# A change to a kernel

A Trainium2 kernel in raw Bass. Each change is traced through the code before it is run; then its result is given, and at the end why.

## The kernel

This version passes the check below. Lines that stand in the diff are not repeated here, as marked.

~~~python
import concourse.bass as bass
from concourse import mybir
from contextlib import ExitStack
TABLES = 39
def build_tower(nc, dense_t, ids, tables, w1_fwd, w1_rev, b1, w2_t, b2, w_top1, b_top1, w_top2,
                b_top2, w_top3, y_out):
    F32, F32R, I32 = mybir.dt.float32, mybir.dt.float32r, mybir.dt.int32
    ALU = mybir.AluOpType
    ACT = mybir.ActivationFunctionType
    AX = mybir.AxisListType.X
    P = 128
    BATCH, FIELDS = ids.shape
    D = tables[0].shape[1]
    S = b1.shape[0]
    BLOCKS = BATCH // P
    TILES = 4
    STEPS_PER_BLOCK = D // TILES
# ... lines 18 to 42 stand in the diff
    DENSE = dense_t.shape[0]
    ctx = ExitStack()
    with ctx:
        def sb(name, shape, dt=F32):
            return ctx.enter_context(nc.sbuf_tensor(name, shape, dt))
        def pb(name, shape):
            return ctx.enter_context(nc.psum_tensor(name, shape, F32))
        def sem(name):
            return ctx.enter_context(nc.semaphore(name))
        ids_sb = sb("ids_sb", [P, BLOCKS * FIELDS], I32)
# ... lines 53 to 60 stand in the diff
        w1r = sb("w1r", [KR, KT, S])
        w1s = sb("w1s", [KR, KT, S])
        w2 = sb("w2", [S, FIELDS * S])
        w2_hi = sb("w2_hi", [S, FIELDS * S], F32R)
        w2_lo = sb("w2_lo", [S, FIELDS * S], F32R)
        b1c = sb("b1c", [S, 1])
        b2r = sb("b2r", [P, S])
# ... lines 68 to 77 stand in the diff
        p1_t = sb("p1_t", [S, BATCH])
        p2_n = sb("p2_n", [P, BLOCKS, S])
        p2_t = sb("p2_t", [S, BATCH])
        dense = sb("dense", [DENSE, BATCH])
        wt1 = sb("wt1", [P, 2, HID1])
        wt1_dense = sb("wt1_dense", [DENSE, HID1])
        wt2 = sb("wt2", [P, C1, HID2])
        wt3 = sb("wt3", [P, C2])
        bt1 = sb("bt1", [P, C1])
        bt2 = sb("bt2", [P, C2])
        hid1 = sb("hid1", [P, C1, BATCH])
        hid2 = sb("hid2", [P, C2, BATCH])
# ... lines 90 to 96 stand in the diff
        w2_in = sem("w2_in")
        bias_in = sem("bias_in")
        mlp_in = sem("mlp_in")
        ones_set = sem("ones_set")
        ident_set = sem("ident_set")
        ids_staged = sem("ids_staged")
        rows_in = sem("rows_in")
        x0_ready = sem("x0_ready")
# ... lines 105 to 113 stand in the diff
        lo_done = sem("lo_done")
        p1_done = sem("p1_done")
        ya_full = sem("ya_full")
        yv_full = sem("yv_full")
        prod_done = sem("prod_done")
        added = sem("added")
        macs = sem("macs")
# ... lines 121 to 126 stand in the diff
        p2t_set = sem("p2t_set")
        h1_full = sem("h1_full")
        h1_set = sem("h1_set")
        h2_full = sem("h2_full")
        h2_set = sem("h2_set")
        y_full = sem("y_full")
        y_set = sem("y_set")
        y_stored = sem("y_stored")
        def x0_scalar(i, q, m):
            return x0[:, bass.ds(i * STEP_X0 + (m * TILES + q), 1)]
        def w2_cols(w, g, n):
            return w[:, GM * g * S:(GM * g + n) * S]
        block = ctx.enter_context(nc.Block())
        @block.sync
# ... lines 141 to 147 stand in the diff
                             src[0:full, :].rearrange("(t p) s -> p t s", p=KR)).then_inc(w1_in, 16)
# ... lines 149 to 154 stand in the diff
            sp.dma_start(wt2[:], w_top2.rearrange("(k p) n -> p k n", p=P)).then_inc(mlp_in, 16)
# ... lines 156 to 161 stand in the diff
        @block.gpsimd
        def _(pool):
            def stage_ids(blk):
                nc.gpsimd.tensor_copy(ids_blk[:], ids_sb[:, bass.ds(blk * FIELDS, FIELDS)]).then_inc(ids_staged, 1)
                pool.wait_ge(ids_staged, blk + 1)
            def gather(fields):
                for f in fields:
                    nc.gpsimd.indirect_dma_start(
                        out=rows[:, f * D:(f + 1) * D], out_offset=None, in_=tables[f],
# ... lines 171 to 198 stand in the diff
                    pool.wait_ge(x0_ready, (blk + 1) * STEPS_PER_BLOCK)
                    stage_ids(blk + 1)
                for k in range(STEPS_PER_BLOCK):
                    for q in range(TILES):
                        add_tile(blk * STEPS_PER_BLOCK + k, q)
                        if gathers and k < GATHER_STEPS:
                            f = (k * TILES + q) * per_tile
                            gather(range(min(f, FIELDS), min(f + per_tile, FIELDS)))
                    if gathers and k == GATHER_STEPS - 1:
                        spread_x0(blk + 1)
            pool.wait_ge(ids_in, 16)
            stage_ids(0)
            gather(range(FIELDS))
            nc.gpsimd.memset(ones[:], 1.0).then_inc(ones_set, 1)
            pool.wait_ge(ones_set, 1)
            nc.gpsimd.affine_select(out=ident[:], in_=ones[:], compare_op=ALU.is_equal, fill=0.0, base=0,
                                    pattern=[[-1, P]], channel_multiplier=1).then_inc(ident_set, 1)
            spread_x0(0)
            block_of_steps(0, True)
# ... lines 218 to 264 stand in the diff
                out = bank[:, 0:n * S]
                hi, lo = x1_hi[:, q * P:(q + 1) * P], x1_lo[:, q * P:(q + 1) * P]
                nc.tensor.matmul(out, hi, w2_cols(w2_hi, g, n), start=True, stop=False)
                nc.tensor.matmul(out, hi, w2_cols(w2_lo, g, n), start=False, stop=False)
                nc.tensor.matmul(out, lo, w2_cols(w2_hi, g, n), start=False, stop=True).then_inc(full, 1)
            def step(i, last):
                for q in range(TILES):
                    if q == 0:
                        pe.wait_ge(lo_done, i * 2 + 1)
                    if q == TILES - 1:
# ... lines 275 to 290 stand in the diff
            with nc.tensor.Fori(1, STEPS - 1) as i:
                step(i, False)
            step(STEPS - 1, True)
# ... lines 294 to 327 stand in the diff
                    act.wait_ge(lo_done, i * 2)
                    act.wait_ge(p1_done, i)
                nc.scalar.activation(x1[:], x1_ps[:], ACT.Relu, bias=b1c[:, 0:1]).then_inc(x1_done, 1)
            def split_hi(i, part):
                cols = slice(0, NS - P) if part == 0 else slice(NS - P, NS)
                act.wait_ge(x1_done, i + 1)
                if not (isinstance(i, int) and i == 0):
                    act.wait_ge(ya_full, i * (TILES * NA) - (NA if part == 0 else 0))
                nc.scalar.copy(x1_hi[:, cols], x1[:, cols]).then_inc(hi_done, 1)
            def products(i, q, k):
# ... lines 338 to 373 stand in the diff
            step(0, False)
            with nc.scalar.Fori(1, STEPS - 1) as i:
# ... lines 376 to 405 stand in the diff
                nc.vector.tensor_tensor(x1_lo[:, cols], x1[:, cols], x1_hi[:, cols], ALU.subtract).then_inc(lo_done, 1)
            def sum_x1(i):
                dve.wait_ge(x1_done, i + 1)
                nc.vector.tensor_reduce(p1[:, bass.ds(i * P, P)], x1[:].rearrange("s (q b) -> s b q", b=P),
                                        AX, ALU.add).then_inc(p1_done, 1)
            def mac_group(i, q, k):
                g, n = V_GROUPS[k]
                tile = i * TILES + q
# ... lines 414 to 420 stand in the diff
                    if op == 0:
                        nc.vector.scalar_tensor_tensor(out=half, in0=y, scalar=x, in1=b2r[:], op0=ALU.mult,
                                                       op1=ALU.add).then_inc(macs, 1)
                    elif op == 1:
                        nc.vector.tensor_scalar(half, y, x, None, ALU.mult).then_inc(macs, 1)
                    else:
                        dve.wait_ge(macs, tile * V_OPS + (op - 1))
                        nc.vector.scalar_tensor_tensor(out=half, in0=y, scalar=x, in1=half, op0=ALU.mult,
# ... lines 429 to 451 stand in the diff
                    else:
                        dve.wait_ge(p2_done, tile)
                        nc.vector.scalar_tensor_tensor(out=out, in0=total[:], scalar=0.0, in1=out, op0=ALU.max,
# ... lines 455 to 472 stand in the diff
            dve.wait_ge(w1_in, 16 * 4)
            nc.vector.tensor_tensor(w1s[:, 0:KT - 1, :], w1f[:, 0:KT - 1, :], w1r[:, 0:KT - 1, :],
                                    ALU.add).then_inc(w1_fold, 1)
            dve.wait_ge(w1_fold, 1)
            nc.vector.tensor_copy(w1s[0:FIELDS, 0, :], w1f[0:FIELDS, 0, :])
            nc.vector.tensor_tensor(w1s[0:k_rows[-1], KT - 1, :], w1f[0:k_rows[-1], KT - 1, :],
                                    w1r[0:k_rows[-1], KT - 1, :], ALU.add).then_inc(w1_fold, 1)
# ... lines 480 to 494 stand in the diff
                                    p1[:].rearrange("s (k j b) -> s k b j", k=BLOCKS, b=P),
                                    AX, ALU.add).then_inc(p_sums, 1)
            dve.wait_ge(p2_done, STEPS * TILES)
            nc.vector.tensor_reduce(p2_n[:], p2[:].rearrange("p (k j s) -> p k s j", k=BLOCKS, s=S),
                                    AX, ALU.add).then_inc(p_sums, 1)
def kernel(**inputs):
    import numpy as np
    import concourse.bacc as bacc
    from concourse import mybir as mb
    from concourse.bass_utils import run_bass_kernel_spmd
    fields = TABLES
    shifts = (fields + 1) // 2
    m = np.tile(np.arange(fields), shifts)
    far = (m + np.repeat(np.arange(shifts), fields)) % fields
    w1 = np.asarray(inputs["L0_rec_W1"])
    def columns(a):
        return np.asarray(a).reshape(-1, 128).T
    arrays = {
        "dense_t": np.asarray(inputs["dense_ctx"]).T,
        "ids": inputs["ids"],
        **{f"tbl_{f}": inputs[f"tbl_{f}"] for f in range(fields)},
        "w1_fwd": w1[:, m, far].T,
        "w1_rev": w1[:, far, m].T,
        "b1": inputs["L0_rec_b1"],
        "w2_t": np.asarray(inputs["L0_rec_W2"]).transpose(1, 2, 0).reshape(128, -1),
        "b2": inputs["L0_rec_b2"],
        "w_top1": inputs["W_top1"], "b_top1": columns(inputs["b_top1"]),
        "w_top2": inputs["W_top2"], "b_top2": columns(inputs["b_top2"]),
        "w_top3": columns(inputs["W_top3"]),
    }
    arrays = {k: np.ascontiguousarray(a) for k, a in arrays.items()}
    batch = arrays["ids"].shape[0]
    nc = bacc.Bacc("TRN2", target_bir_lowering=False, num_devices=1)
    aps = {k: nc.dram_tensor(k, a.shape, mb.dt.from_np(a.dtype), kind="ExternalInput").ap() for k, a in arrays.items()}
    tables = [aps.pop(f"tbl_{f}") for f in range(fields)]
    y_out = nc.dram_tensor("y_out", (batch, 1), mb.dt.float32, kind="ExternalOutput").ap()
    build_tower(nc, tables=tables, y_out=y_out, **aps)
    result = run_bass_kernel_spmd(nc, [arrays], core_ids=[0])
    return result.results[0]["y_out"]
~~~

## The check

Each version is built for the chip and then run in the instruction-level simulator with its race detector on. The run must end, and the outputs must be finite and agree with the reference within bounds. A version can fail by a data race, a semaphore race, a deadlock, NaN or inf, wrong values, a read of memory that it has not written, or a refusal by the build. The simulator fills memory that was never written with NaN and refuses most reads of bytes that still belong to an earlier tile.

## Change 1, to the kernel above

~~~diff
--- before.py
+++ after.py
@@ -18,25 +18,34 @@
     STEPS = BLOCKS * STEPS_PER_BLOCK
     SHIFTS = (FIELDS + 1) // 2
     PAIRS = FIELDS * SHIFTS
-    KT = -(-PAIRS // P)
-    KR = 112
+    KS = P // FIELDS
+    KR = KS * FIELDS
+    KT = -(-SHIFTS // KS)
     k_rows = [min(KR, PAIRS - KR * t) for t in range(KT)]
     WIDE = FIELDS + SHIFTS - 1
-    STEP_X0 = WIDE * TILES
-    FD = FIELDS * TILES
+    STEP_X0 = FIELDS * TILES
     NS = TILES * P
+    PAIR = 2
     GM = 4
-    groups = [(g, min(GM, FIELDS - GM * g)) for g in range(-(-FIELDS // GM))]
-    NG = len(groups)
-    V_GROUPS, A_GROUPS = groups[0::2], groups[1::2]
+    KINDS = "AVAVAAVAAV"
+    NG = len(KINDS)
+    groups = [(g, min(GM, FIELDS - GM * g)) for g in range(NG)]
+    V_GROUPS = [x for x in groups if KINDS[x[0]] == "V"]
+    A_GROUPS = [x for x in groups if KINDS[x[0]] == "A"]
     NV, NA = len(V_GROUPS), len(A_GROUPS)
     V_OPS = sum(n for _, n in V_GROUPS)
-    ADDS = NA - 1
-    V_RING, A_RING = 2, 4
-    PROD_RING = 4
-    assert (TILES * NV) % V_RING == 0 and (TILES * NA) % A_RING == 0 and (TILES * NA) % PROD_RING == 0
-    Z_CHUNKS = 5
-    ZS = SHIFTS // Z_CHUNKS
+    ADDS = NA - 2
+    V_RING, A_RING = 4, 3
+    assert (TILES * NV) % V_RING == 0 and (TILES * NA) % A_RING == 0
+    assert GM * NG >= FIELDS and all(n == GM for _, n in A_GROUPS)
+    T_AT = 1
+    X0T_AT = 3
+    PAIRS_AT = [17 + 2 * t for t in range(KT)]
+    L1_AT = [19 + 2 * t for t in range(KT)]
+    RELU_AT = L1_AT[-1] + 2
+    LO_AT = RELU_AT + 2
+    P1_AT = 11
+    FINISH_AT = [1, 3, 4, 6, 8]
     GATHER_STEPS = 3
     HID1, HID2 = w_top1.shape[1], w_top2.shape[1]
     C1, C2 = HID1 // P, HID2 // P
@@ -53,8 +62,12 @@
         ids_blk = sb("ids_blk", [P, FIELDS], I32)
         rows = sb("rows", [P, FIELDS * D])
         x0 = sb("x0", [P, STEPS * STEP_X0])
-        pairs = sb("pairs", [P, PAIRS * TILES])
-        pairs_t = sb("pairs_t", [KR, KT, NS])
+        x0_step = sb("x0_step", [P, STEP_X0])
+        x0_t = sb("x0_t", [PAIR * FIELDS, TILES // PAIR, P])
+        scratch = nc.dram_tensor("x0_scratch", (WIDE, NS), F32, kind="Internal").ap()
+        near = sb("near", [KR, NS])
+        far = sb("far", [KR, KT, NS])
+        pairs = sb("pairs", [KR, KT, NS])
         ident = sb("ident", [P, P])
         ones = sb("ones", [P, P])
         w1f = sb("w1f", [KR, KT, S])
@@ -68,10 +81,10 @@
         x1 = sb("x1", [S, NS])
         x1_hi = sb("x1_hi", [S, NS], F32R)
         x1_lo = sb("x1_lo", [S, NS], F32R)
-        prod = sb("prod", [P, PROD_RING, GM * S])
+        prod = sb("prod", [P, NA, GM * S])
         psum_g = sb("psum_g", [P, 2, GM * S])
         acc = sb("acc", [P, 2, 2 * S])
-        fold = sb("fold", [P, 2 * S])
+        fold = sb("fold", [P, GM * S])
         total = sb("total", [P, S])
         p1 = sb("p1", [S, STEPS * P])
         p2 = sb("p2", [P, STEPS * S])
@@ -90,7 +103,6 @@
         y_sb = sb("y_sb", [1, BATCH])
         yv = [pb(f"yv{i}", [P, GM * S]) for i in range(V_RING)]
         ya = [pb(f"ya{i}", [P, GM * S]) for i in range(A_RING)]
-        pt = pb("pt", [P, NS])
         x1_ps = pb("x1_ps", [P, NS])
         ids_in = sem("ids_in")
         w1_in = sem("w1_in")
@@ -105,9 +117,12 @@
         w1_fold = sem("w1_fold")
         w2_hi_set = sem("w2_hi_set")
         w2_lo_set = sem("w2_lo_set")
+        x0_staged = sem("x0_staged")
+        x0t_full = sem("x0t_full")
+        x0t_set = sem("x0t_set")
+        scratch_in = sem("scratch_in")
+        factors_in = sem("factors_in")
         pairs_done = sem("pairs_done")
-        pt_full = sem("pt_full")
-        pt_read = sem("pt_read")
         l1_done = sem("l1_done")
         x1_done = sem("x1_done")
         hi_done = sem("hi_done")
@@ -121,6 +136,7 @@
         fold_a = sem("fold_a")
         fold_b = sem("fold_b")
         fold_c = sem("fold_c")
+        fold_d = sem("fold_d")
         p2_done = sem("p2_done")
         p_sums = sem("p_sums")
         p2t_full = sem("p2t_full")
@@ -141,7 +157,6 @@
         def _(sp):
             sp.dma_start(ids_sb[:].rearrange("p (k f) -> p k f", f=FIELDS),
                          ids.rearrange("(k p) f -> p k f", p=P)).then_inc(ids_in, 16)
-            sp.dma_start(w2[:], w2_t).then_inc(w2_in, 16)
             full = KR * (KT - 1)
             for dst, src in ((w1f, w1_fwd), (w1r, w1_rev)):
                 sp.dma_start(dst[:, 0:KT - 1, :],
@@ -149,6 +164,7 @@
                 sp.dma_start(dst[0:k_rows[-1], KT - 1, :], src[full:PAIRS, :]).then_inc(w1_in, 16)
             sp.dma_start(b1c[:], b1.rearrange("(s a) -> s a", a=1)).then_inc(bias_in, 16)
             sp.dma_start(b2r[:], b2.partition_broadcast(P)).then_inc(bias_in, 16)
+            sp.dma_start(w2[:], w2_t).then_inc(w2_in, 16)
             sp.dma_start(dense[:], dense_t).then_inc(mlp_in, 16)
             sp.dma_start(wt1[:], w_top1[0:2 * P, :].rearrange("(k p) n -> p k n", p=P)).then_inc(mlp_in, 16)
             sp.dma_start(wt1_dense[:], w_top1[2 * P:2 * P + DENSE, :]).then_inc(mlp_in, 16)
@@ -156,6 +172,25 @@
             sp.dma_start(wt3[:], w_top3).then_inc(mlp_in, 16)
             sp.dma_start(bt1[:], b_top1).then_inc(mlp_in, 16)
             sp.dma_start(bt2[:], b_top2).then_inc(mlp_in, 16)
+            def spread_factors(i):
+                if not (isinstance(i, int) and i == 0):
+                    sp.wait_ge(pairs_done, i * KT)
+                sp.wait_ge(x0t_set, i + 1)
+                for r in range(PAIR):
+                    to = scratch.rearrange("f (j r b) -> f j r b", r=PAIR, b=P)[:, :, r, :]
+                    of = x0_t[r * FIELDS:(r + 1) * FIELDS]
+                    sp.dma_start(to[0:FIELDS], of).then_inc(scratch_in, 16)
+                    sp.dma_start(to[FIELDS:WIDE], of[0:WIDE - FIELDS]).then_inc(scratch_in, 16)
+                sp.wait_ge(scratch_in, (i + 1) * (32 * PAIR))
+                for j in range(KS):
+                    part = slice(j * FIELDS, (j + 1) * FIELDS)
+                    n = len(range(j, SHIFTS, KS))
+                    src = bass.AP(scratch.tensor, j * NS, [[NS, FIELDS], [KS * NS, n], [1, NS]])
+                    sp.dma_start(near[part, :], scratch[0:FIELDS, :]).then_inc(factors_in, 16)
+                    sp.dma_start(far[part, 0:n, :], src).then_inc(factors_in, 16)
+            spread_factors(0)
+            with nc.sync.Fori(1, STEPS) as i:
+                spread_factors(i)
             sp.wait_ge(y_set, 1)
             sp.dma_start(y_out.rearrange("b a -> a b"), y_sb[:]).then_inc(y_stored, 16)
             sp.wait_ge(y_stored, 16)
@@ -171,28 +206,24 @@
                         in_offset=bass.IndirectOffsetOnAxis(ap=ids_blk[:, f:f + 1], axis=0)).then_inc(rows_in, 16)
             def spread_x0(blk):
                 pool.wait_ge(rows_in, (blk + 1) * (16 * FIELDS))
-                src = rows[:].rearrange("p (f k t) -> p k f t", k=STEPS_PER_BLOCK, t=TILES)
                 n = STEPS_PER_BLOCK * STEP_X0
-                dst = x0[:, bass.ds(blk * n, n)].rearrange("p (k f t) -> p k f t", k=STEPS_PER_BLOCK, t=TILES)
-                for k in range(STEPS_PER_BLOCK):
-                    nc.gpsimd.tensor_copy(dst[:, k, 0:FIELDS], src[:, k])
-                    last = nc.gpsimd.tensor_copy(dst[:, k, FIELDS:WIDE], src[:, k, 0:WIDE - FIELDS])
-                last.then_inc(x0_ready, STEPS_PER_BLOCK)
+                nc.gpsimd.tensor_copy(
+                    x0[:, bass.ds(blk * n, n)].rearrange("p (k f t) -> p k f t", k=STEPS_PER_BLOCK, t=TILES),
+                    rows[:].rearrange("p (f k t) -> p k f t", k=STEPS_PER_BLOCK, t=TILES)
+                ).then_inc(x0_ready, STEPS_PER_BLOCK)
             def add_tile(i, q):
                 tile = i * TILES + q
+                out = psum_g[:, q % 2, :]
                 for j in range(ADDS):
-                    n = A_GROUPS[j + 1][1] * S
-                    slot = (q * NA + j + 1) % PROD_RING
-                    out = psum_g[:, q % 2, 0:n]
                     pool.wait_ge(prod_done, tile * NA + (j + 2))
                     if j == 0:
                         if not (isinstance(i, int) and i == 0 and q < 2):
                             pool.wait_ge(fold_a, tile - 1)
-                        before = prod[:, (q * NA) % PROD_RING, 0:n]
+                        before = prod[:, 0, :]
                     else:
                         pool.wait_ge(added, tile * ADDS + j)
                         before = out
-                    nc.gpsimd.tensor_tensor(out, before, prod[:, slot, 0:n], ALU.add).then_inc(added, 1)
+                    nc.gpsimd.tensor_tensor(out, before, prod[:, j + 1, :], ALU.add).then_inc(added, 1)
             def block_of_steps(blk, gathers):
                 per_tile = -(-FIELDS // (GATHER_STEPS * TILES))
                 if gathers:
@@ -218,47 +249,37 @@
             with nc.gpsimd.Fori(1, BLOCKS - 1) as blk:
                 block_of_steps(blk, True)
             block_of_steps(BLOCKS - 1, False)
-        def pt_at(t):
-            return 2 * t + 1
-        def l1_at(t):
-            return 2 * t + 4
-        def next_step_work(q, g):
-            pos = (q - 1) * NG + g
-            if q in (1, 2):
-                return [("pt", t) for t in range(KT) if pt_at(t) == pos] + \
-                       [("l1", t) for t in range(KT) if l1_at(t) == pos]
-            return []
         @block.tensor
         def _(pe):
-            def transpose_pairs(i, t):
-                pe.wait_ge(pairs_done, (i + 1) * Z_CHUNKS)
-                if not (isinstance(i, int) and i == 0 and t == 0):
-                    pe.wait_ge(pt_read, i * KT + t)
+            def transpose_x0(i):
+                pe.wait_ge(x0_staged, i + 1)
+                if not (isinstance(i, int) and i == 0):
+                    pe.wait_ge(x1_done, i)
+                n = PAIR * FIELDS
+                for j in range(TILES // PAIR):
+                    last = nc.tensor.transpose(x1_ps[0:n, j * P:(j + 1) * P], x0_step[:, j * n:(j + 1) * n], ident[:])
+                last.then_inc(x0t_full, 1)
+            def layer1(i, t):
+                pe.wait_ge(pairs_done, i * KT + (t + 1))
+                if t == 0:
+                    pe.wait_ge(x0t_set, i + 1)
                 n = k_rows[t]
-                src = pairs[:].rearrange("p (k t) -> p t k", t=TILES)
-                for q in range(TILES):
-                    last = nc.tensor.transpose(pt[0:n, q * P:(q + 1) * P], src[:, q, KR * t:KR * t + n], ident[:])
-                last.then_inc(pt_full, 1)
-            def layer1(i, t):
-                pe.wait_ge(pt_read, i * KT + (t + 1))
-                if t == 0 and not (isinstance(i, int) and i == 0):
-                    pe.wait_ge(x1_done, i)
-                n = k_rows[t]
-                last = nc.tensor.matmul(x1_ps[:], w1s[0:n, t, :], pairs_t[0:n, t, :],
+                last = nc.tensor.matmul(x1_ps[:], w1s[0:n, t, :], pairs[0:n, t, :],
                                         start=(t == 0), stop=(t == KT - 1))
                 if t == KT - 1:
                     last.then_inc(l1_done, 1)
             def layer2(i, q, g, n):
                 tile = i * TILES + q
-                k = g // 2
                 static = isinstance(i, int)
-                if g % 2 == 0:
+                if KINDS[g] == "V":
+                    k = V_GROUPS.index((g, n))
                     if not (static and tile * NV + k < V_RING):
                         back = k - V_RING
                         done = sum(m for _, m in V_GROUPS[:back % NV + 1]) + (back // NV) * V_OPS
                         pe.wait_ge(macs, tile * V_OPS + done)
                     bank, full = yv[(q * NV + k) % V_RING], yv_full
                 else:
+                    k = A_GROUPS.index((g, n))
                     if not (static and tile * NA + k < A_RING):
                         pe.wait_ge(prod_done, tile * NA + (k - A_RING + 1))
                     bank, full = ya[(q * NA + k) % A_RING], ya_full
@@ -275,16 +296,16 @@
                         pe.wait_ge(lo_done, i * 2 + 2)
                     for g, n in groups:
                         layer2(i, q, g, n)
-                        for kind, t in ([] if last else next_step_work(q, g)):
-                            (transpose_pairs if kind == "pt" else layer1)(i + 1, t)
+                        at = q * NG + g
+                        if not last and at == T_AT:
+                            transpose_x0(i + 1)
+                        if not last and at in L1_AT:
+                            layer1(i + 1, L1_AT.index(at))
             pe.wait_ge(ident_set, 1)
+            transpose_x0(0)
+            pe.wait_ge(w1_fold, 2)
             for t in range(KT):
-                transpose_pairs(0, t)
-                if t == 0:
-                    pe.wait_ge(w1_fold, 2)
-                if t > 0:
-                    layer1(0, t - 1)
-            layer1(0, KT - 1)
+                layer1(0, t)
             pe.wait_ge(w2_hi_set, 1)
             pe.wait_ge(w2_lo_set, 1)
             step(0, False)
@@ -294,34 +315,40 @@
             pe.wait_ge(mlp_in, 16 * 7)
             pe.wait_ge(p_sums, 2)
             for k in range(BLOCKS):
-                last = nc.tensor.transpose(pt[:, k * P:(k + 1) * P], p2_n[:, k, :], ident[:])
+                last = nc.tensor.transpose(x1_ps[:, k * P:(k + 1) * P], p2_n[:, k, :], ident[:])
             last.then_inc(p2t_full, 1)
             for c in range(C1):
                 cols = slice(c * P, (c + 1) * P)
-                nc.tensor.matmul(ya[c][:], wt1[:, 0, cols], p1_t[:], start=True, stop=False)
-                nc.tensor.matmul(ya[c][:], wt1_dense[:, cols], dense[:], start=False, stop=False)
+                nc.tensor.matmul(yv[c][:], wt1[:, 0, cols], p1_t[:], start=True, stop=False)
+                nc.tensor.matmul(yv[c][:], wt1_dense[:, cols], dense[:], start=False, stop=False)
                 pe.wait_ge(p2t_set, 1)
-                nc.tensor.matmul(ya[c][:], wt1[:, 1, cols], p2_t[:], start=False, stop=True).then_inc(h1_full, 1)
+                nc.tensor.matmul(yv[c][:], wt1[:, 1, cols], p2_t[:], start=False, stop=True).then_inc(h1_full, 1)
             for k in range(C1):
                 pe.wait_ge(h1_set, k + 1)
                 for c in range(C2):
-                    last = nc.tensor.matmul(yv[c][:], wt2[:, k, c * P:(c + 1) * P], hid1[:, k, :],
+                    last = nc.tensor.matmul(ya[c][:], wt2[:, k, c * P:(c + 1) * P], hid1[:, k, :],
                                             start=(k == 0), stop=(k == C1 - 1))
                     if k == C1 - 1:
                         last.then_inc(h2_full, 1)
             for k in range(C2):
                 pe.wait_ge(h2_set, k + 1)
-                last = nc.tensor.matmul(x1_ps[0:1, :], wt3[:, k:k + 1], hid2[:, k, :],
+                last = nc.tensor.matmul(ya[C2][0:1, :], wt3[:, k:k + 1], hid2[:, k, :],
                                         start=(k == 0), stop=(k == C2 - 1))
             last.then_inc(y_full, 1)
         @block.scalar
         def _(act):
-            def copy_pairs(i, t):
-                act.wait_ge(pt_full, i * KT + (t + 1))
-                if t == 0 and not (isinstance(i, int) and i == 0):
-                    act.wait_ge(l1_done, i)
-                n = k_rows[t]
-                nc.scalar.copy(pairs_t[0:n, t, :], pt[0:n, :]).then_inc(pt_read, 1)
+            def stage_x0(i):
+                act.wait_ge(x0_ready, i + 1)
+                if not (isinstance(i, int) and i == 0):
+                    act.wait_ge(x0t_full, i)
+                nc.scalar.copy(x0_step[:].rearrange("p (t f) -> p f t", t=TILES),
+                               x0[:, bass.ds(i * STEP_X0, STEP_X0)].rearrange("p (f t) -> p f t", t=TILES)
+                               ).then_inc(x0_staged, 1)
+            def copy_x0t(i):
+                act.wait_ge(x0t_full, i + 1)
+                if not (isinstance(i, int) and i == 0):
+                    act.wait_ge(scratch_in, i * (32 * PAIR))
+                nc.scalar.copy(x0_t[:].rearrange("p j b -> p (j b)"), x1_ps[0:PAIR * FIELDS, 0:TILES // PAIR * P]).then_inc(x0t_set, 1)
             def relu_x1(i):
                 act.wait_ge(l1_done, i + 1)
                 if not (isinstance(i, int) and i == 0):
@@ -338,36 +365,36 @@
                 g, n = A_GROUPS[k]
                 tile = i * TILES + q
                 act.wait_ge(ya_full, tile * NA + (k + 1))
-                if not (isinstance(i, int) and tile * NA + k < PROD_RING):
-                    back = k - PROD_RING
-                    act.wait_ge(added, tile * ADDS + ((back // NA) * ADDS + max(back % NA, 1)))
+                if not (isinstance(i, int) and tile == 0):
+                    if k <= ADDS:
+                        act.wait_ge(added, (tile - 1) * ADDS + max(k, 1))
+                    else:
+                        act.wait_ge(fold_a, tile)
                 bank = ya[(q * NA + k) % A_RING]
-                slot = (q * NA + k) % PROD_RING
                 for j in range(n):
-                    last = nc.scalar.activation(prod[:, slot, j * S:(j + 1) * S], bank[:, j * S:(j + 1) * S],
+                    last = nc.scalar.activation(prod[:, k, j * S:(j + 1) * S], bank[:, j * S:(j + 1) * S],
                                                 ACT.Copy, scale=x0_scalar(i, q, GM * g + j))
                 last.then_inc(prod_done, 1)
             def step(i, last):
-                act.wait_ge(x0_ready, i + 1)
+                if not last:
+                    stage_x0(i + 1)
                 for q in range(TILES):
-                    for g, _n in groups:
-                        if g % 2:
-                            products(i, q, g // 2)
-                        if not last:
-                            for kind, t in next_step_work(q, g):
-                                if kind == "pt":
-                                    copy_pairs(i + 1, t)
-                            if (q, g) == (2, 7):
-                                relu_x1(i + 1)
-                            if (q, g) == (3, 1):
-                                split_hi(i + 1, 0)
-                            if (q, g) == (3, NG - 1):
-                                split_hi(i + 1, 1)
+                    for g, n in groups:
+                        if KINDS[g] == "A":
+                            products(i, q, A_GROUPS.index((g, n)))
+                        at = q * NG + g
+                        if not last and at == X0T_AT:
+                            copy_x0t(i + 1)
+                        if not last and at == RELU_AT:
+                            relu_x1(i + 1)
+                            split_hi(i + 1, 0)
+                if not last:
+                    split_hi(i + 1, 1)
+            stage_x0(0)
+            copy_x0t(0)
             act.wait_ge(w2_in, 16)
             nc.scalar.copy(w2_hi[:], w2[:]).then_inc(w2_hi_set, 1)
             act.wait_ge(bias_in, 32)
-            for t in range(KT):
-                copy_pairs(0, t)
             relu_x1(0)
             split_hi(0, 0)
             split_hi(0, 1)
@@ -376,30 +403,26 @@
                 step(i, False)
             step(STEPS - 1, True)
             act.wait_ge(p2t_full, 1)
-            nc.scalar.copy(p2_t[:], pt[:]).then_inc(p2t_set, 1)
+            nc.scalar.copy(p2_t[:], x1_ps[:]).then_inc(p2t_set, 1)
             act.wait_ge(mlp_in, 16 * 7)
             for c in range(C1):
                 act.wait_ge(h1_full, c + 1)
-                nc.scalar.activation(hid1[:, c, :], ya[c][:], ACT.Relu, bias=bt1[:, c:c + 1]).then_inc(h1_set, 1)
+                nc.scalar.activation(hid1[:, c, :], yv[c][:], ACT.Relu, bias=bt1[:, c:c + 1]).then_inc(h1_set, 1)
             for c in range(C2):
                 act.wait_ge(h2_full, c + 1)
-                nc.scalar.activation(hid2[:, c, :], yv[c][:], ACT.Relu, bias=bt2[:, c:c + 1]).then_inc(h2_set, 1)
+                nc.scalar.activation(hid2[:, c, :], ya[c][:], ACT.Relu, bias=bt2[:, c:c + 1]).then_inc(h2_set, 1)
             act.wait_ge(y_full, 1)
-            nc.scalar.copy(y_sb[:], x1_ps[0:1, :]).then_inc(y_set, 1)
+            nc.scalar.copy(y_sb[:], ya[C2][0:1, :]).then_inc(y_set, 1)
         @block.vector
         def _(dve):
-            def multiply_pairs(i, c):
-                if c == 0:
-                    dve.wait_ge(x0_ready, i + 1)
+            def multiply_pairs(i, t):
+                if t == 0:
+                    dve.wait_ge(factors_in, i * (32 * KS) + 32 * KS)
                     if not (isinstance(i, int) and i == 0):
-                        dve.wait_ge(pt_full, i * KT)
-                near = x0[:, bass.ds(i * STEP_X0, FD)]
-                far = x0[:, bass.ds(i * STEP_X0 + c * ZS * TILES, FD)]
-                part = list(near.ap[0])
-                near = bass.AP(near.tensor, near.offset, [part, [0, ZS], [1, FD]])
-                far = bass.AP(far.tensor, far.offset, [part, [TILES, ZS], [1, FD]])
-                out = pairs[:, c * ZS * FD:(c + 1) * ZS * FD].rearrange("p (z f) -> p z f", z=ZS)
-                nc.vector.tensor_tensor(out, near, far, ALU.mult).then_inc(pairs_done, 1)
+                        dve.wait_ge(l1_done, i)
+                n = k_rows[t]
+                nc.vector.tensor_tensor(pairs[0:n, t, :], near[0:n, :], far[0:n, t, :],
+                                        ALU.mult).then_inc(pairs_done, 1)
             def split_lo(i, part):
                 cols = slice(0, NS - P) if part == 0 else slice(NS - P, NS)
                 dve.wait_ge(hi_done, i * 2 + (part + 1))
@@ -414,7 +437,7 @@
                 dve.wait_ge(yv_full, tile * NV + (k + 1))
                 bank = yv[(q * NV + k) % V_RING]
                 for j in range(n):
-                    op = GM * k + j
+                    op = sum(m for _, m in V_GROUPS[:k]) + j
                     half = acc[:, q % 2, (op % 2) * S:(op % 2 + 1) * S]
                     y = bank[:, j * S:(j + 1) * S]
                     x = x0_scalar(i, q, GM * g + j)
@@ -429,23 +452,27 @@
                                                        op1=ALU.add).then_inc(macs, 1)
             def finish_tile(i, q, part):
                 tile = i * TILES + q
+                begun = isinstance(i, int) and tile == 0
                 if part == 0:
                     dve.wait_ge(added, (tile + 1) * ADDS)
-                    if not (isinstance(i, int) and tile == 0):
-                        dve.wait_ge(fold_c, tile)
-                    g = psum_g[:, q % 2, :]
-                    nc.vector.tensor_tensor(fold[:], g[:, 0:2 * S], g[:, 2 * S:4 * S], ALU.add).then_inc(fold_a, 1)
+                    dve.wait_ge(prod_done, (tile + 1) * NA)
+                    if not begun:
+                        dve.wait_ge(fold_d, tile)
+                    nc.vector.tensor_tensor(fold[:], psum_g[:, q % 2, :], prod[:, NA - 1, :], ALU.add).then_inc(fold_a, 1)
                 if part == 1:
                     dve.wait_ge(fold_a, tile + 1)
-                    dve.wait_ge(macs, (tile + 1) * V_OPS)
-                    nc.vector.tensor_tensor(fold[:], fold[:], acc[:, q % 2, :], ALU.add).then_inc(fold_b, 1)
+                    nc.vector.tensor_tensor(fold[:, 0:2 * S], fold[:, 0:2 * S], fold[:, 2 * S:4 * S], ALU.add).then_inc(fold_b, 1)
                 if part == 2:
                     dve.wait_ge(fold_b, tile + 1)
-                    if not (isinstance(i, int) and tile == 0):
-                        dve.wait_ge(p2_done, tile)
-                    nc.vector.tensor_tensor(total[:], fold[:, 0:S], fold[:, S:2 * S], ALU.add).then_inc(fold_c, 1)
+                    dve.wait_ge(macs, (tile + 1) * V_OPS)
+                    nc.vector.tensor_tensor(fold[:, 0:2 * S], fold[:, 0:2 * S], acc[:, q % 2, :], ALU.add).then_inc(fold_c, 1)
                 if part == 3:
                     dve.wait_ge(fold_c, tile + 1)
+                    if not begun:
+                        dve.wait_ge(p2_done, tile)
+                    nc.vector.tensor_tensor(total[:], fold[:, 0:S], fold[:, S:2 * S], ALU.add).then_inc(fold_d, 1)
+                if part == 4:
+                    dve.wait_ge(fold_d, tile + 1)
                     out = p2[:, bass.ds(i * S, S)]
                     if q == 0:
                         nc.vector.tensor_scalar(out, total[:], 0.0, None, ALU.max).then_inc(p2_done, 1)
@@ -455,18 +482,21 @@
                                                        op1=ALU.add).then_inc(p2_done, 1)
             def step(i, first, last):
                 for q in range(TILES):
-                    for k in range(NV):
-                        mac_group(i, q, k)
-                        if k >= 1:
+                    for g, n in groups:
+                        if KINDS[g] == "V":
+                            mac_group(i, q, V_GROUPS.index((g, n)))
+                        at = q * NG + g
+                        if g in FINISH_AT:
+                            part = FINISH_AT.index(g)
                             if q > 0:
-                                finish_tile(i, q - 1, k - 1)
+                                finish_tile(i, q - 1, part)
                             elif not first:
-                                finish_tile(i - 1, TILES - 1, k - 1)
-                        if q == 0 and not last:
-                            multiply_pairs(i + 1, k)
-                        if (q, k) == (1, 0):
+                                finish_tile(i - 1, TILES - 1, part)
+                        if at == P1_AT:
                             sum_x1(i)
-                        if (q, k) == (3, 1) and not last:
+                        if not last and at in PAIRS_AT:
+                            multiply_pairs(i + 1, PAIRS_AT.index(at))
+                        if not last and at == LO_AT:
                             split_lo(i + 1, 0)
                 if not last:
                     split_lo(i + 1, 1)
@@ -480,15 +510,15 @@
             dve.wait_ge(w2_hi_set, 1)
             nc.vector.tensor_tensor(w2_lo[:], w2[:], w2_hi[:], ALU.subtract).then_inc(w2_lo_set, 1)
             dve.wait_ge(bias_in, 32)
-            for c in range(Z_CHUNKS):
-                multiply_pairs(0, c)
+            for t in range(KT):
+                multiply_pairs(0, t)
             split_lo(0, 0)
             split_lo(0, 1)
             step(0, True, False)
             with nc.vector.Fori(1, STEPS - 1) as i:
                 step(i, False, False)
             step(STEPS - 1, False, True)
-            for part in range(4):
+            for part in range(len(FINISH_AT)):
                 finish_tile(STEPS - 1, TILES - 1, part)
             dve.wait_ge(p1_done, STEPS)
             nc.vector.tensor_reduce(p1_t[:].rearrange("s (k b) -> s k b", b=P),
~~~

### Trace

1. Hunks, in order.
- Constants: KS=3, KR=117, KT=7, STEP_X0=156. `KINDS = "AVAVAAVAAV"` replaces strict alternation. NA=6, NV=4, V_OPS=15, ADDS=4, V_RING=4, A_RING=3.
- Buffers: adds `x0_step`, `x0_t`, DRAM `scratch`, `near`, `far`, and reshapes `pairs`; `prod` gets 6 slots, `fold` 512 columns; `pt` goes.
- Semaphores: `x0_staged`, `x0t_full`, `x0t_set`, `scratch_in`, `factors_in`, `fold_d` in; `pt_full`, `pt_read` out.
- sync: `w2` load later; new `spread_factors` loop.
- gpsimd: one copy per block into `x0`; `add_tile` uses fixed slots.
- tensor: `transpose_x0` into `x1_ps`, `layer1` from `pairs`, `layer2` by kind, tail banks swapped.
- scalar: `stage_x0`, `copy_x0t`, new `products` waits, new positions for `relu_x1` and `split_hi`.
- vector: `multiply_pairs` on near/far, five-part `finish_tile`, new positions.

2. Space. PSUM: 4 + 3 + 1 = 8 banks of 2 KiB, which fits exactly. SBUF: pair buffers go from 26816 to 32368 bytes, `prod` +4096, `fold` +1024, `x0` shrinks by 304 bytes per step. D and the hidden widths are not printed, so no total can be formed; at 32 steps the net growth is 944 bytes, at 16 it is 5808.

3. Does the pair order match w1? Row j*39+m of tile t should be shift 3t+j. `near[part]` holds fields 0..38. `src` has offset j*NS and steps NS, 3*NS, so it holds field row m+j+3t. For j=1, t=6, m=38 that is row 57, the last of WIDE=58. For j=2, n=6, so `far[78:117, 6]` is unwritten, but `k_rows[6]` = 780-702 = 78 stops before it. The order matches, and no unwritten byte is read.

4. Does scratch hold the right values? `x0_step` column is t*39+f. The transpose of columns j*78.. gives row r*39+f for t=2j+r, and `to` is column (2j+r)*128+b. Rows 39..57 take `of[0:19]`. Correct. The partition starts at 39 and 78 belong only to DMAs; the compute operands start at 0.

5. DMA ordering. Per step `scratch_in` rises 4*16=64, matching `32 * PAIR`; `factors_in` rises 6*16=96, matching `32 * KS`. Sync waits for the whole 64 before reading scratch, as the Trainium skill's DMA page demands for a dependent DMA. For step 1, `sp.wait_ge(pairs_done, 7)` follows vector's wait on `factors_in` >= 96, so scratch, near and far are all free. `copy_x0t(1)` waits `scratch_in` >= 64 before overwriting `x0_t`. Each count is reached before the next batch can be issued, so no wait has two ways to be met.

6. `x1_ps` now has two roles. `transpose_x0(i+1)` waits `x1_done` >= i+1, so relu i has read it. `layer1(i+1, 0)` waits `x0t_set` >= i+2, so the copy has read it. It then starts with start=True over the full bank. `relu_x1` waits `l1_done`. Closed.

7. `pairs` overwrite: `multiply_pairs(i+1, 0)` waits `l1_done` >= i+1, given after the last layer1 matmul of step i. Closed. Vector no longer waits `x0_ready`, but `factors_in` depends on `x0t_set`, `x0t_full`, `x0_staged` and so on `x0_ready`.

8. Rings. For V with k=0, back=-4 and done=4-15=-11, so `macs` >= (tile-1)*15+4: the bank's old group is consumed. With k=3, done=0, giving tile*15. For A, `prod_done` >= tile*6+k-2 covers the group three earlier. `prod` slot k<=4 waits on add max(k,1) of the previous tile; slot 5 waits `fold_a` >= tile, and its reader is part 0. `psum_g` waits `fold_a` >= tile-1, two tiles back. All fit.

9. Can the engines wait in a circle? In step i, tensor does the transpose after position 1 and scalar copies it at 3. Vector multiplies t at 17+2t, tensor does layer1 t at 19+2t, ending at 31; scalar relus at 33; vector splits at 35. Each consumer is at a later position than its producer. `stage_x0` at the start of a block's last step needs the next block's spread, which gpsimd does at k=2; with four or more steps a block that is earlier. No cycle appears.

10. `split_hi` is not altered, but its meaning rests on group order. It writes `x1_hi[:, cols]` after `act.wait_ge(ya_full, i * (TILES * NA) - (NA if part == 0 else 0))`. Who reads these bytes? `layer2` through `hi = x1_hi[:, q*P:(q+1)*P]`, for every group, V as well as A. Before the change group 9 was odd and therefore A, so the last `ya_full` of a tile followed its last matmuls. Now `KINDS[9]` is "V": the last A group of a tile is 8, and group 9 signals only `yv_full`.

11. Part 0, run for step 1: it is called in step 0 at position 33 and writes columns 0..383, read by tiles 0 to 2. The stated wait is `ya_full` >= 18, which is group 8 of tile 2. But scalar has already done the products of tile 3 groups 0 and 2, so `ya_full` >= 20. The tensor page says matmuls complete in program order, so group 9 of tile 2 is finished. This half is safe.

12. Part 1, run for step 1: it is called at the end of step 0 and writes columns 384..511. The wait is `ya_full` >= 24, met by the third matmul of group 8, tile 3. Tensor then issues group 9 of tile 3: three matmuls, all reading `x1_hi[:, 384:512]` or `x1_lo` there. Does another scalar wait cover them? Products k=5 wait `ya_full` 24 and `fold_a` 3; part 1 waits `x1_done` >= 2, which follows layer1 at position 31, before group 9. Scalar never waits on `yv_full`, nor on the `macs` of that group. No semaphore chain leads from those reads to the scalar write. It recurs at the end of every step but the last.

13. Is `x1_lo` exposed likewise? `split_lo(i+1, 1)` comes after vector's `mac_group` for group 9, which waits `yv_full` 16 in step 0. Ordered.

14. Remaining: `fold` chains through `fold_a` to `fold_d`; the `acc` half is read in part 2 before vector writes it again two tiles on. Tail: `ya[C2]` needs C2<=2, which the old `yv[c]` already forced, and `yv[c]` has four banks. No fault there.

15. Weighing: values and counts agree, and no cycle is found. The fault is the write-after-read on `x1_hi` columns 384..511 between scalar's `split_hi(i+1, 1)` and tensor's group 9 of tile 3. Scalar's four products may hide it in time, but no wait orders it, so the race detector should report it at the end of step 0. The unprinted SBUF total is a lesser risk. Forecast: a data race.

Verdict before the run: it fails with a data race (chance of passing: 6 in 100).

### Result

The version failed with a data race.

~~~text
RaceCondition: Single-core race (core 0)
WRITE(x1_hi) without proper synchronization with prior op READ(x1_hi) which is PE instruction #137, but this WRITE is only synchronized with PE instructions through #135.
Prior Instruction I-1612 :  PE Matmult out=[dt.float32@yv3_set:[[512, 128], [1, 384]]] in=[dt.float32r@w2_lo_set+4608:[[4992, 128], [1, 384]], dt.float32r@x1_hi_set+384:[[512, 128], [1, 128]]] start_tensor_calc=False stop_tensor_calc=False tile_size=(128, 128) tile_position=(0, 0) 
Current Instruction I-2284 : ACT TensorCopy wait:S[ya_full]>=24 out=[dt.float32r@x1_hi_set+384:[[512, 128], [1, 128]]] in=[dt.float32@x1_set+384:[[512, 128], [1, 128]]]  update:S[hi_done]++1
~~~

## Trying a fix

Step 12 found this fault. The message's write is `split_hi(i+1, 1)` on `x1_hi`, waiting `ya_full` >= 24 and covering PE through #135; #137 is group 9's read into `yv3`. The wait should count `yv_full`, the semaphore of each tile's last group.

~~~diff
--- before.py
+++ after.py
@@ -360,5 +360,5 @@
                 act.wait_ge(x1_done, i + 1)
                 if not (isinstance(i, int) and i == 0):
-                    act.wait_ge(ya_full, i * (TILES * NA) - (NA if part == 0 else 0))
+                    act.wait_ge(yv_full, i * (TILES * NV) - (NV if part == 0 else 0))
                 nc.scalar.copy(x1_hi[:, cols], x1[:, cols]).then_inc(hi_done, 1)
             def products(i, q, k):
~~~

Part 1 for step 1 now waits `yv_full` >= 16, signalled by tile 3's group 9; part 0 waits 12, tile 2's group 9. Program order covers every earlier read, A groups included. The new wait could close a circle, but group 9 needs only `macs` through tile 2, which no later scalar copy holds up. No memory is added. A fault hidden behind the first remains the main risk. Chance of passing: 88 in 100.

The patched version passed the check.

The pass confirms the patch in the simulator with its race detector; the patched version was not run on a chip. It cures the fault: part 1 now follows group 9 of tile 3, and gives up only its overlap with that group, which was the race. Part 0's new wait for 12 adds no order in step 0, since by step 11 scalar already holds `ya_full` 20. No other printed wait needs mending.

## Why change 1 failed

A wait covers tensor work only up to the increment that it names; that comes from the code and the message. The Trainium skill's architecture page says engines run in parallel and meet only through semaphores. Before the change group 9 was odd, so it was an A group and gave each tile's last `ya_full`. A chip could feed group 9 the next step's values; that was not run.

The trace in hindsight. Step 12 decided it, prepared by step 10. Step 11's clearance of part 0 recounts correctly: 18 is required and 20 is already held, with group 9 of tile 2 issued before. The space sum in step 2 left D and the hidden widths open, and step 9 assumed four or more steps in a block; the pass of the patched version, which has the same buffers and the same spread at k=2, settles both.

To carry over. When work is redistributed among groups that signal different semaphores, recheck every wait that used one semaphore's count to mean "all readers of this buffer are done": find the last reader in issue order and which semaphore it raises.
